# A change to a kernel

A Trainium2 kernel in Tile for eight cores. Each change is traced through the code before it is run; then its result is given, and at the end why.

## The reference

~~~python
import numpy as np
import jax
import jax.numpy as jnp
def _softmax(x, axis=-1):
    return jax.nn.softmax(x, axis=axis)
def _gelu(x):
    return jax.nn.gelu(x, approximate=True)
def _silu(x):
    return jax.nn.silu(x)
def _sigmoid(x):
    return jax.nn.sigmoid(x)
def _layernorm(x, axis=-1, eps=1e-05):
    m = jnp.mean(x, axis=axis, keepdims=True)
    v = jnp.var(x, axis=axis, keepdims=True)
    return (x - m) / jnp.sqrt(v + eps)
def _scatter_add(tgt, idx, src, axis=0):
    return tgt.at[idx].add(src)
def _segment_sum(src, seg, n):
    return jax.ops.segment_sum(src, seg, n)
kernel_name = 'mk_flamingo_gated_d1_seqx_r4_a6f72b'
def setup_float32(seed: int=0):
    np.random.seed(seed)
    _w = jnp.asarray
    def _rec_inputs():
        import jax
        import jax.numpy as jnp
        _rk = jax.random.key(0)
        x = -7.109e-05 + 0.9999 * jax.random.normal(jax.random.fold_in(_rk, 1), (4, 512, 512), jnp.float32)
        _lenS = 512 - jax.random.randint(jax.random.fold_in(_rk, 7), (4,), 0, max(1, 512 // 4) + 1, jnp.int32)
        _lenS2 = 512 - jax.random.randint(jax.random.fold_in(_rk, 8), (4,), 0, max(1, 512 // 4) + 1, jnp.int32)
        _ctx_512P = jax.random.normal(jax.random.fold_in(_rk, 11), (4, 16, 128), jnp.float32)
        _ctx_512c = jax.random.dirichlet(jax.random.fold_in(_rk, 511), 0.3 * jnp.ones((16,), jnp.float32), (4, 512))
        _ctx_512t = jnp.einsum('bsk,bkd->bsd', _ctx_512c, _ctx_512P)
        _ctx_512t = _ctx_512t * jax.lax.rsqrt(jnp.mean(jnp.square(_ctx_512t)) + 1e-12) * 0.953939
        ctx_512 = 2.81802e-05 + 1.00001 * (_ctx_512t + 0.3 * jax.random.normal(jax.random.fold_in(_rk, 611), (4, 512, 128), jnp.float32))
        _g = jax.random.normal(jax.random.fold_in(_rk, 9001), (2, 1), jnp.float32)
        _g = jnp.sign(_g) * jnp.maximum(jnp.abs(_g), 1.0) + (_g == 0) * 1.0
        g_xattn = _g[0]
        g_ffn = _g[1]
        return (x, ctx_512, g_xattn, g_ffn)
    x, ctx_512, g_xattn, g_ffn = _rec_inputs()
    def _L0_xattn_setup():
        import jax, jax.numpy as jnp
        import numpy as np
        EPS = 1e-06
        IMAGE_DIMS = 512
        key = jax.random.key(0)
        k1, k2, k3 = jax.random.split(key, 3)
        B, I, J, D = (16, 512, 512, 128)
        p = jax.random.normal(k1, (B, I, J), dtype=jnp.float32)
        k_v = jax.random.normal(k2, (B, J, D), dtype=jnp.float32)
        W_k = jax.random.normal(k3, (D, D), dtype=jnp.float32) * (1.0 / np.sqrt(D))
        b_k = jnp.zeros((D,), dtype=jnp.float32)
        ln_gamma = jnp.ones((J,), dtype=jnp.float32)
        ln_beta = jnp.zeros((J,), dtype=jnp.float32)
        return {'p': p, 'k_v': k_v, 'W_k': W_k, 'b_k': b_k, 'ln_gamma': ln_gamma, 'ln_beta': ln_beta}
    _L0_xattn_all = _L0_xattn_setup()
    _L0_xattn_in = {k: v for k, v in _L0_xattn_all.items() if k in ('W_k', 'b_k', 'ln_gamma', 'ln_beta')}
    del _L0_xattn_all
    def _L0_ffn_setup():
        import jax, jax.numpy as jnp
        import numpy as np
        B, S, H = (2, 256, 512)
        E, K, F = (8, 2, 352)
        N_SHARED = 2
        FS = F * N_SHARED
        ROUTED_SCALE = 1.0
        def _swiglu_mlp(x, wg, wu, wd):
            return jax.nn.silu(x @ wg.T) * (x @ wu.T) @ wd.T
        key = jax.random.key(0)
        ks = jax.random.split(key, 8)
        def w(k, shape, fan_in):
            return jax.random.normal(k, shape, jnp.float32) * (1.0 / np.sqrt(fan_in))
        return {'hidden_states': jax.random.normal(ks[0], (B, S, H), jnp.float32), 'gate_weight': w(ks[1], (E, H), H), 'w_gate': w(ks[2], (E, F, H), H), 'w_up': w(ks[3], (E, F, H), H), 'w_down': w(ks[4], (E, H, F), F), 'sw_gate': w(ks[5], (FS, H), H), 'sw_up': w(ks[6], (FS, H), H), 'sw_down': w(ks[7], (H, FS), FS)}
    _L0_ffn_all = _L0_ffn_setup()
    _L0_ffn_in = {k: v for k, v in _L0_ffn_all.items() if k in ('gate_weight', 'w_gate', 'w_up', 'w_down', 'sw_gate', 'sw_up', 'sw_down')}
    del _L0_ffn_all
    return {'x': x, 'ctx_512': ctx_512, 'g_xattn': g_xattn, 'g_ffn': g_ffn, 'L0_xattn_W_k': _L0_xattn_in['W_k'], 'L0_xattn_b_k': _L0_xattn_in['b_k'], 'L0_xattn_ln_gamma': _L0_xattn_in['ln_gamma'], 'L0_xattn_ln_beta': _L0_xattn_in['ln_beta'], 'L0_ffn_gate_weight': _L0_ffn_in['gate_weight'], 'L0_ffn_w_gate': _L0_ffn_in['w_gate'], 'L0_ffn_w_up': _L0_ffn_in['w_up'], 'L0_ffn_w_down': _L0_ffn_in['w_down'], 'L0_ffn_sw_gate': _L0_ffn_in['sw_gate'], 'L0_ffn_sw_up': _L0_ffn_in['sw_up'], 'L0_ffn_sw_down': _L0_ffn_in['sw_down']}
def reference_float32(x, ctx_512, g_xattn, g_ffn, L0_xattn_W_k, L0_xattn_b_k, L0_xattn_ln_gamma, L0_xattn_ln_beta, L0_ffn_gate_weight, L0_ffn_w_gate, L0_ffn_w_up, L0_ffn_w_down, L0_ffn_sw_gate, L0_ffn_sw_up, L0_ffn_sw_down):
    import jax
    import jax.numpy as jnp
    def _L0_xattn_ref(p, k_v, W_k, b_k, ln_gamma, ln_beta):
        import jax, jax.numpy as jnp
        import numpy as np
        EPS = 1e-06
        IMAGE_DIMS = 512
        kv = k_v @ W_k.T + b_k
        out = jnp.einsum('bij,bjd->bid', p, kv)
        scale = IMAGE_DIMS ** (-0.5)
        sim = jnp.einsum('bid,bjd->bij', out, kv) * scale
        mu = jnp.mean(sim, axis=-1, keepdims=True)
        var = jnp.var(sim, axis=-1, keepdims=True)
        sim = (sim - mu) * jax.lax.rsqrt(var + EPS) * ln_gamma + ln_beta
        attn = jax.nn.softmax(sim, axis=-1)
        return attn
    def _L0_ffn_ref(hidden_states, gate_weight, w_gate, w_up, w_down, sw_gate, sw_up, sw_down):
        import jax, jax.numpy as jnp
        import numpy as np
        B, S, H = (2, 256, 512)
        E, K, F = (8, 2, 352)
        N_SHARED = 2
        FS = F * N_SHARED
        ROUTED_SCALE = 1.0
        def _swiglu_mlp(x, wg, wu, wd):
            return jax.nn.silu(x @ wg.T) * (x @ wu.T) @ wd.T
        b, s, h = hidden_states.shape
        x = hidden_states.reshape(-1, h)
        T = x.shape[0]
        logits = x.astype(jnp.float32) @ gate_weight.astype(jnp.float32).T
        scores = jax.nn.softmax(logits, axis=-1)
        topk_w, topk_idx = jax.lax.top_k(scores, K)
        topk_w = topk_w / (jnp.sum(topk_w, axis=-1, keepdims=True) + 1e-20)
        topk_w = topk_w * ROUTED_SCALE
        cw = jnp.zeros((T, E), jnp.float32).at[jnp.arange(T)[:, None], topk_idx].add(topk_w)
        g = jax.nn.silu(jnp.einsum('th,efh->tef', x, w_gate)) * jnp.einsum('th,efh->tef', x, w_up)
        expert_out = jnp.einsum('tef,ehf->teh', g, w_down)
        y = jnp.einsum('te,teh->th', cw, expert_out).reshape(b, s, h)
        y = y + _swiglu_mlp(x, sw_gate, sw_up, sw_down).reshape(b, s, h)
        return y
    x = x + jnp.tanh(g_xattn[0]) * _L0_xattn_ref(_layernorm(x, axis=-1), ctx_512, L0_xattn_W_k, L0_xattn_b_k, L0_xattn_ln_gamma, L0_xattn_ln_beta)
    x = x + jnp.tanh(g_ffn[0]) * _L0_ffn_ref(_layernorm(x, axis=-1), L0_ffn_gate_weight, L0_ffn_w_gate, L0_ffn_w_up, L0_ffn_w_down, L0_ffn_sw_gate, L0_ffn_sw_up, L0_ffn_sw_down)
    return x
_drawn_inputs = setup_float32
def setup_float32(seed=0):
    import zlib
    import numpy as np
    out = dict(_drawn_inputs(seed))
    spreads = {'L0_xattn_b_k': (0.0, 2.0),
     'L0_xattn_ln_gamma': (1.0, 0.6),
     'L0_xattn_ln_beta': (0.0, 2.0)}
    factors = {'ctx_512': 3.975, 'L0_xattn_W_k': 8.0}
    for name, (base, spread) in spreads.items():
        noise = np.random.default_rng([zlib.crc32(name.encode()), seed]).standard_normal(out[name].shape)
        drawn = base * np.exp(spread * noise) if base else spread * noise
        out[name] = jnp.asarray(drawn.astype(out[name].dtype))
    for name, factor in factors.items():
        out[name] = (out[name] * factor).astype(out[name].dtype)
    return out
def setup_inputs():
    return {k: jnp.asarray(v).astype(jnp.bfloat16) for k, v in setup_float32(0).items()}
def reference(**inputs):
    out = reference_float32(**{k: v.astype(jnp.float32) for k, v in inputs.items()})
    return jax.tree.map(lambda v: v.astype(jnp.bfloat16), out)
~~~

## The kernel

This version passes the check below. Parts that the changes do not touch are left out, as marked.

~~~python
from concourse import bass, mybir
from concourse.libnrt import (
    PhysicalAddress,
    get_dma_mask_from_physical,
    logical_to_physical_core_id,
)
F32 = mybir.dt.float32
BF = mybir.dt.bfloat16
I32 = mybir.dt.int32
ALU = mybir.AluOpType
ACTF = mybir.ActivationFunctionType
AX = mybir.AxisListType
C8 = ("core_a", "core_b", "hbm")
E, CAP = 8, 128
ROUND = 128
FT = (128, 128, 96)
S512 = 512 ** -0.5
def input_shard_spec():
    return {
        "x": (("core_a", "core_b"), "hbm", None),
        "ctx_512": (("core_a", "core_b"), None, None),
        "L0_ffn_w_gate": (C8, None, None),
        "L0_ffn_w_up": (C8, None, None),
        "L0_ffn_w_down": (C8, None, None),
        "L0_ffn_sw_gate": ("hbm", ("core_a", "core_b")),
        "L0_ffn_sw_up": ("hbm", ("core_a", "core_b")),
        "L0_ffn_sw_down": (("core_a", "core_b"), "hbm"),
    }
def flat(ap):
    n = len(ap.shape) - 1
    names = " ".join("abcd"[:n])
    return ap.rearrange(f"p {names} -> p ({names})") if n > 1 else ap
def flat8(ap):
    n = len(ap.shape) - 2
    names = " ".join("abcd"[:n])
    return ap.rearrange(f"p r {names} -> p r ({names})") if n > 1 else ap
def kernel(tc, ins, outs):
    with tc.sbuf_pool(name="sb", bufs=1) as sb, tc.psum_pool(name="pm", bufs=1) as pmm, tc.manual_schedule():
        body(tc, ins, outs[0], sb, pmm)
def body(tc, ins, out, sb, pmm):
    nc = tc.nc
    V, S, G, PE, SP = nc.vector, nc.scalar, nc.gpsimd, nc.tensor, nc.sync
    def tile(shape, dt, name):
        return sb.tile(shape, dt, name=name)
    mm = [pmm.tile([128, 512], F32, name=f"mm{i}") for i in range(5)]
    tw = pmm.tile([128, 512], F32, name="tw")
    acc = [pmm.tile([128, 512], F32, name=f"acc{i}") for i in range(2)]
    turn = [0]
    def bank():
        turn[0] += 1
        return mm[turn[0] % 5]
    def bf(t):
        return t[:].bitcast(BF)
    x_sb = tile([128, 2, 512], BF, "x_sb")
# ... lines 55 to 61 left out
    sd_sb = tile([128, 352], BF, "sd_sb")
    wg_sb = tile([128, 3, 512], BF, "wg_sb")
    wu_sb = tile([128, 3, 512], BF, "wu_sb")
    wd_sb = tile([128, 4, 352], BF, "wd_sb")
# ... lines 66 to 68 left out
    SP.dma_start(out=su_sb[:], in_=ins["L0_ffn_sw_up"].rearrange("(p m) h -> p m h", m=4))
    SP.dma_start(out=gb[:, 0, :], in_=ins["L0_xattn_ln_gamma"][:].unsqueeze(0))
    SP.dma_start(out=gb[:, 1, :], in_=ins["L0_xattn_ln_beta"][:].unsqueeze(0))
    SP.dma_start(out=sd_sb[:], in_=ins["L0_ffn_sw_down"][:, :])
    for m in range(3):
        for dst, nm in ((wg_sb, "L0_ffn_w_gate"), (wu_sb, "L0_ffn_w_up")):
            SP.dma_start(out=dst[0:FT[m], m, :], in_=ins[nm][0, 128 * m:128 * m + FT[m], :])
    SP.dma_start(out=wd_sb[:], in_=ins["L0_ffn_w_down"][0].rearrange("(c p) f -> p c f", p=128))
    ident = tile([128, 128], BF, "ident")
    onesm = tile([128, 128], BF, "onesm")
# ... lines 79 to 86 left out
    iotab = tile([128, CAP], BF, "iotab")
    iotah = tile([128, 512], mybir.dt.float16, "iotah")
    gT = tile([128, 3, E * CAP], BF, "gT")
    yT = tile([128, 4, 512 + CAP], BF, "yT")
    xs = tile([128, 4, E * CAP], BF, "xs")
    mS = tile([128, 2, 352], BF, "mS")
    mSD = tile([128, 384], BF, "mSD")
    sb_su = tile([128, 3, 256], BF, "su")
    mG = [tile([128, 4, 2, fm], BF, f"mG{m}") for m, fm in enumerate(FT)]
    mD = [tile([128, 384], BF, f"mD{h}") for h in range(4)]
    aS = tile([128, 8, 2, 352], BF, "aS")
    aSD = tile([128, 8, 3, 128], BF, "aSD")
    aGt = [tile([128, 64 * fm + 128 - fm], BF, f"aG{m}") for m, fm in enumerate(FT)]
    aG = [t[:, 0:64 * fm].rearrange("p (r f) -> p r f", r=8) for t, fm in zip(aGt, FT)]
    aD = [tile([128, 8, 3, 128], BF, f"aD{h}") for h in range(4)]
    o_sb = tile([128, 4, 256], BF, "o_sb")
    o_all = tile([128, 4, 8, 256], BF, "o_all")
    V.memset(ident[:], 0.0)
    V.memset(nhalf[:], -0.5)
    V.memset(phalf[:], 0.5)
    V.memset(onesm[:], 1.0 / 512)
    V.memset(nonem[:], -1.0 / 512)
    V.memset(ones1[:], 1.0)
    V.memset(neg1[:], -1.0)
    V.memset(acc[0][96:128, 128:192], 0.0)
    V.memset(aGt[2][:, 64 * 96:], 0.0)
    for n in (3, 4, 1):
        V.memset(mm[n][:], 0.0)
    S.activation(warm[:], nhalf[:], ACTF.Exp)
    for n in (2, 0):
        S.activation(mm[n][:], nhalf[:, 0:1].to_broadcast([128, 512]), ACTF.Copy, scale=0.0)
    G.affine_select(out=ident[:], in_=ident[:], compare_op=ALU.not_equal, fill=1.0, base=0,
                    pattern=[[-1, 128]], channel_multiplier=1)
    G.dma_start(out=w_sb[:], in_=ins["L0_xattn_W_k"][:, :])
    G.dma_start(out=gx[:, 0:1], in_=ins["g_xattn"][:].unsqueeze(0).to_broadcast([128, 1]))
    G.dma_start(out=gx[:, 1:2], in_=ins["g_ffn"][:].unsqueeze(0).to_broadcast([128, 1]))
    G.dma_start(out=gw_sb[:], in_=ins["L0_ffn_gate_weight"][:, :])
    pieces = [(flat(mS[:]), flat8(aS[:]))] + [(flat(mG[m][:]), aG[m]) for m in range(3)] + \
        [(mD[h][:], flat8(aD[h][:])) for h in range(2)] + [(mSD[:], flat8(aSD[:]))] + \
        [(mD[h][:], flat8(aD[h][:])) for h in range(2, 4)]
    with tc.collective(replica_groups=[list(range(8))], shared_outs=[a for _, a in pieces] + [o_all[:]],
                       sems=len(pieces) + 6) as cc:
        def gather(n):
            m_, a_ = pieces[n]
            inc = cc.remote_dma_broadcast_einops(a_, m_, remote_sem=cc.sems[n], repeat="R p f -> S p R f")
            cc.wait_inc(cc.sems[n], inc, acquire=[a_])
        for _ in range(17):
            PE.matmul(acc[1][:, 0:128], onesm[:], ones1[:], start=True, stop=True)
        xT = tile([128, 4, 256], BF, "xT")
        p_x = [bf(bank()), bf(bank())]
        xv = x_sb[:].rearrange("p i (q m) -> p i m q", m=4)
        def x_T(u):
            for m in range(2):
                for i in range(2):
                    PE.transpose(p_x[u][:, m * 256 + i * 128:m * 256 + i * 128 + 128], xv[:, i, 2 * u + m, :], ident[:])
            (S.copy, V.tensor_copy)[u](xT[:, 2 * u:2 * u + 2, :].rearrange("p a b -> p (a b)"), p_x[u][:, 0:512])
        p_mean = bank()
        for m in range(4):
# ... lines 145 to 162 left out
        st = [tile([128, 6], F32, f"st{i}") for i in range(2)]
        mv = [tile([128, 2], F32, f"mv{i}") for i in range(2)]
        epsb = [tile([128, 1], F32, f"epsb{i}") for i in range(2)]
        m2 = [tile([128, 1], F32, f"m2{i}") for i in range(2)]
        nb = [tile([128, 1], F32, f"nb{i}") for i in range(2)]
        x_T(1)
        p_u, p_ac = mm[0], acc[0]
        PE.matmul(p_ac[:], a_sb[:], ctxcT[:], start=True, stop=True)
        acT = tile([128, 512], BF, "acT")
        V.tensor_copy(acT[:], p_ac[:])
        ngam, nbet = tile([128, 512], BF, "ngam"), mm[2]
        for m in range(4):
            PE.matmul(p_u[:, 0:256], ctxc[:, m, :], xT[:, m, :], start=(m == 0), stop=(m == 3))
        uT = tile([128, 256], BF, "uT")
        S.copy(uT[:], p_u[:, 0:256])
        p = bf(tw)
        for q, t in enumerate((sg_sb, su_sb)):
            for m in range(4):
                o = q * 352 + m * 88
                PE.transpose(p[:, o:o + 88], t[:, m, :], ident[0:88, 0:88])
        S.copy(mS[:].rearrange("c q (p m) -> c q m p", m=4), p[:, 0:704].rearrange("c (q m p) -> c q m p", q=2, m=4))
        gather(0)
        PE.matmul(mm[1][:], neg1[:], gb[:, 0, :], start=True, stop=True)
        S.copy(ngam[:], mm[1][:])
        def stats(i):
            V.bn_aggr(mv[i][:], st[i][:])
            V.tensor_scalar(epsb[i][:], mv[i][:, 1:2], 1e-5, 512e-6, ALU.add, ALU.mult)
        V.bn_stats(st[0][:], x_sb[:, 0, :])
        stats(0)
        V.bn_stats(st[1][:], x_sb[:, 1, :])
        stats(1)
        acTg = tile([128, 512], BF, "acTg")
        V.tensor_tensor(acTg[:], p_ac[:], ngam[:], ALU.mult)
        def gate_up_T(m, t):
            fm = FT[m]
            p = bf(t)
            for k in range(4):
                for q, w in enumerate((wg_sb, wu_sb)):
                    o = (k * 2 + q) * fm
                    PE.transpose(p[:, o:o + fm], w[0:fm, m, k * 128:(k + 1) * 128], ident[0:fm, 0:fm])
            return flat(mG[m][:]), p[:, 0:8 * fm]
        def down_T(src, dst, t, o):
            p = bf(t)
            for m, fm in enumerate(FT):
                PE.transpose(p[0:fm, o + m * 128:o + (m + 1) * 128], src[:, 128 * m:128 * m + fm], ident[:])
            return dst[:], p[:, o:o + 384]
        p_s = [mm[3], mm[4]]
        p_g = [mm[1], mm[0]]
        p_w = mm[3]
        turn[0] = 0
        def spin(n, t=p_w):
            for _ in range(n):
                PE.matmul(t[:], a_sb[:], acT[:], start=True, stop=True)
        def sims(t, w):
            for i in range(2):
                PE.matmul(t[i][:], uT[:, i * 128:(i + 1) * 128], w[:], start=True, stop=True)
        sims(p_s, acT)
        PE.matmul(nbet[:], neg1[:], gb[:, 1, :], start=True, stop=True)
        dG = [gate_up_T(m, (acc[1], tw)[m]) for m in range(2)]
        sims(p_g, acTg)
        dG.append(gate_up_T(2, acc[0]))
        zt = [tile([128, 512], F32, f"zt{i}") for i in range(2)]
        ssq = [tile([128, 1], F32, f"ssq{i}") for i in range(2)]
        sd = [tile([128, 1], F32, f"sd{i}") for i in range(2)]
        r = [tile([128, 1], F32, f"r{i}") for i in range(2)]
        for i in range(2):
            S.activation(xs[:, i, 0:512], p_s[i][:], ACTF.Square, scale=S512, accum_out=ssq[i][:])
        tg = tile([128, 2], F32, "tg")
        S.activation(tg[:], gx[:], ACTF.Tanh)
        tgx, tgf = tg[:, 0:1], tg[:, 1:2]
        for i in range(2):
            G.tensor_tensor(ssq[i][:], ssq[i][:], epsb[i][:], ALU.add)
            G.tensor_tensor(sd[i][:], ssq[i][:], phalf[:], ALU.pow)
            S.activation(zt[i][:], nbet[:], ACTF.Identity, scale=sd[i][:])
        V.tensor_copy(dG[0][0][:, 0:512], dG[0][1][:, 0:512])
        V.reciprocal(r[0][:], sd[0][:])
        V.tensor_copy(dG[0][0][:, 512:1024], dG[0][1][:, 512:1024])
        gather(1)
        for i in range(2):
            V.scalar_tensor_tensor(m2[i][:], tgx, 1.0 / 512, mv[i][:, 0:1], ALU.mult, ALU.add)
        for i in range(2):
            V.tensor_scalar(nb[i][:], m2[i][:], -S512, None, ALU.mult)
        G.affine_select(out=utri[:], in_=ones1[:], compare_op=ALU.is_gt, fill=0.0, base=0,
                        pattern=[[1, 128]], channel_multiplier=-1)
        G.iota(iota[:], pattern=[[1, 512]], base=0, channel_multiplier=0, allow_small_or_imprecise_dtypes=True)
        G.tensor_scalar_add(iotab[:], iota[:, 0:CAP], 1.0)
        G.tensor_copy(iotah[:], iota[:])
        ex = [tile([128, 512], F32, f"ex{i}") for i in range(2)]
# ... lines 251 to 261 left out
        def top(i):
            V.tensor_tensor_reduce(zt[i][:], p_g[i][:], zt[i][:], r[i][:], 3.0e38, ALU.add, ALU.min, nmx[i][:])
            S.activation(ex[i][:], zt[i][:], ACTF.Exp, scale=-1.0, bias=nmx[i][:], accum_out=sm[i][:])
        def ratio(i):
            V.reciprocal(rs[i][:], sm[i][:])
            V.tensor_mul(rs[i][:], rs[i][:], tgx)
        def residual(i):
            V.scalar_tensor_tensor(x2[:, i, :], ex[i][:], rs[i][:], x_sb[:, i, :], ALU.mult, ALU.add)
        def square(i):
            S.activation(xs[:, 2 + i, 0:512], x2[:, i, :], ACTF.Square, scale=S512, bias=nb[i][:], accum_out=var[i][:])
        def rstd(i):
            G.tensor_scalar(r2[i][:], var[i][:], 1e-5, None, ALU.add)
            G.tensor_tensor(r2[i][:], r2[i][:], nhalf[:], ALU.pow)
        def norm(i):
            V.tensor_scalar(xhi[:, i, :], x2[:, i, :], m2[i][:], r2[i][:], ALU.subtract, ALU.mult)
        def norm32(i):
            S.activation(ex[i][:], x2[:, i, :], ACTF.Identity, scale=r2[i][:], bias=nm[i][:])
        def shift(i):
            V.scalar_tensor_tensor(nm[i][:], m2[i][:], -1.0, r2[i][:], ALU.mult, ALU.mult)
        p_h = [bf(bank()), bf(bank())]
        def xhi_T(i):
            for k in range(4):
                PE.transpose(p_h[i][:, k * 128:(k + 1) * 128], xhi[:, i, k * 128:(k + 1) * 128], ident[:])
        def xh_evac(i):
            V.tensor_copy(xhT[:, :, i * 128:(i + 1) * 128],
                          p_h[i][:, 0:512].rearrange("p (k t) -> p k t", k=4))
        dD = [down_T(wd_sb[:, h, :], mD[h], acc[1], 384 * h) for h in range(2)]
        spin(4)
        top(0)
        V.reciprocal(r[1][:], sd[1][:])
        top(1)
        dSD = down_T(sd_sb, mSD, mm[2], 512)
        ratio(0)
        residual(0)
        square(0)
        spin(8)
        ratio(1)
        residual(1)
        square(1)
        V.tensor_copy(*dG[1])
        dD += [down_T(wd_sb[:, 2 + h, :], mD[2 + h], tw, 384 * h) for h in range(2)]
        gwT = tile([128, 4, 8], BF, "gwT")
        p_gw = bf(tw)[:, 1024 - 32:1024]
        for k in range(4):
            PE.transpose(p_gw[:, k * 8:(k + 1) * 8], gw_sb[:, k * 128:(k + 1) * 128], ident[0:8, 0:8])
        rstd(0)
        rstd(1)
        gather(2)
        shift(0)
        norm(0)
        xhi_T(0)
        norm32(0)
        S.copy(*dSD)
        xh_evac(0)
        shift(1)
        norm(1)
        norm32(1)
        S.activation(warm[:], var[1][:], ACTF.Silu)
        G.memset(gT[96:128, 2, :], 0.0)
        for h in range(4):
            G.memset(yT[:, h, :], 0.0)
        gs = tile([128, 6, 256], BF, "gs")
        aSDv = aSD[:].rearrange("p (c s) t h -> p s t c h", s=2)
        sl = [tile([128, 512], BF, f"sl{i}") for i in range(4)]
        nsl = [0]
        su = sb_su
        def silu(pg, rows):
            nsl[0] = (nsl[0] + 1) % 4
            o = sl[nsl[0]][0:rows, 0:pg.shape[1]]
            S.activation(o, pg[0:rows, :], ACTF.Silu)
            return o
        def shared(ft, i, between=None):
            n = FT[ft]
            b = bank()
            for q in range(2):
                if q and between:
                    between()
                for half in range(2):
                    o = q * 256 + half * 128
                    for k in range(4):
                        PE.matmul(b[0:n, o:o + 128], aS[:, 2 * k + half, q, ft * 128:ft * 128 + n],
                                  xhT[:, k, i * 128:(i + 1) * 128], start=(k == 0), stop=(k == 3))
            s_ = silu(b[:, 0:256], n)
            o = gs[0:n, 2 * ft:2 * ft + 2, i * 128:(i + 1) * 128]
            u = b[0:n, 256:512]
            eng = V
            if i == 1:
                S.copy(su[0:n, ft, :], u)
                u, eng = su[0:n, ft, :], G
            return lambda: eng.tensor_tensor(o, s_.rearrange("p (a b) -> p a b", a=2),
                                             u.rearrange("p (a b) -> p a b", a=2), ALU.mult)
        p_l = bf(bank())
        def xlo_T(i):
            for k in range(4):
                PE.transpose(p_l[:, i * 512 + k * 128:i * 512 + (k + 1) * 128], xlo[:, i, k * 128:(k + 1) * 128],
                             ident[:])
        def low(i):
            V.tensor_tensor(xlo[:, i, :], ex[i][:], xhi[:, i, :], ALU.subtract)
# ... lines 360 to 364 left out
        xh_evac(1)
        xlo_T(1)
        V.tensor_copy(xlT[:].rearrange("p k (i t) -> p i k t", i=2), p_l.rearrange("p (i k t) -> p i k t", i=2, k=4))
        V.tensor_copy(flat(gwT[:]), p_gw)
        mul10 = shared(1, 0)
        mul00()
        S.copy(*dG[2])
        gather(3)
        p_lg = acc[1][:, 400:416]
        for i in range(2):
            for n, src in enumerate((xhT, xlT)):
                for k in range(4):
                    PE.matmul(p_lg[:, i * 8:i * 8 + 8], src[:, k, i * 128:(i + 1) * 128], gwT[:, k, :],
                              start=(n == 0 and k == 0), stop=(n == 1 and k == 3))
        mul20 = shared(2, 0)
        lg = tile([128, 2, 8], F32, "lg")
        V.tensor_copy(flat(lg[:]), p_lg)
        m8 = tile([128, 2, 8], F32, "m8")
        i8 = tile([128, 2, 8], mybir.dt.uint32, "i8")
# ... lines 384 to 388 left out
        es = els[:, 0]
        iota8 = iota[:, 0:8].unsqueeze(1).unsqueeze(1).to_broadcast([128, 2, 2, 8])
        pick = i8[:, :, 0:2].rearrange("p i s -> p s i").unsqueeze(3).to_broadcast([128, 2, 2, 8])
        for q, op in enumerate((ALU.is_equal, ALU.is_gt)):
            V.tensor_tensor(els[:, q], iota8, pick, op)
# ... lines 394 to 397 left out
        th = tile([128, 2, 8], F32, "th")
        S.activation(flat(th[:]), flat(dd[:]), ACTF.Tanh, scale=0.5)
        mul10()
        p_pos = acc[1][:, 416:448]
        def positions():
            PE.matmul(p_pos[:, 0:8], utri[:], mx2[:, 0, 0, :], start=True, stop=True)
            PE.matmul(p_pos[:, 8:16], ones1[:], mx2[:, 0, 0, :], start=True, stop=False)
            PE.matmul(p_pos[:, 8:16], utri[:], mx2[:, 1, 0, :], start=False, stop=True)
            for i in range(2):
                PE.matmul(p_pos[:, 16:32], ones1[:], mx2[:, i].rearrange("p a b -> p (a b)"),
                          start=(i == 0), stop=(i == 1))
        mul01 = shared(0, 1, positions)
        mul11 = shared(1, 1)
        P = tile([128, 2, 8, CAP], BF, "P")
        pc = p_pos[:, 0:16].rearrange("p (i e) -> p i e", i=2)
        pmb = tile([128, 2, 8], BF, "pmb")
        V.scalar_tensor_tensor(pmb[:], pc, 1.0, mx2[:, :, 0, :], ALU.add, ALU.mult)
        pmf = tile([128, 8], F32, "pmf")
        V.scalar_tensor_tensor(pmf[:], pc[:, 1, :], 1.0, mx2[:, 1, 0, :], ALU.add, ALU.mult)
        tab = tile([1, 24], I32, "tab")
        V.tensor_scalar(tab[:, 0:8], p_pos[0:1, 16:24], 1.0, float(ROUND), ALU.max, ALU.min)
        S.copy(*dD[0])
        S.copy(*dD[1])
        for i, hf in ((0, 0), (1, 0), (0, 1)):
            if hf:
                mul20()
            V.tensor_tensor(P[:, i, 4 * hf:4 * hf + 4], iotab[:].unsqueeze(1).to_broadcast([128, 4, CAP]),
                            pmb[:, i, 4 * hf:4 * hf + 4].unsqueeze(2).to_broadcast([128, 4, CAP]), ALU.is_equal)
        for e in range(4, 8):
            G.tensor_scalar(P[:, 1, e, :], iotab[:], pmf[:, e:e + 1], None, ALU.is_equal)
        pos = tile([128, 32], F32, "pos")
        over = tile([1, 1], F32, "over")
        pv = pos[:, 0:16].rearrange("p (i e) -> p i e", i=2)
        el = tile([128, 2, 8], F32, "el")
        hm = tile([128, 2, 8], F32, "hm")
        gather(4)
        gather(5)
        mul01()
        mul11()
# ... lines 437 to 463 left out
        def gate_up(m, hf, by_pool=False):
            fm = FT[m]
            pg, pu = bank(), bank()
            for q, dst in enumerate((pg, pu)):
                for ee in range(4):
                    e = 4 * hf + ee
                    for k in range(4):
                        w0 = ((e * 4 + k) * 2 + q) * fm
                        PE.matmul(dst[:, ee * CAP:(ee + 1) * CAP].shape_from_register(srs[e]),
                                  aGt[m][:, w0:w0 + 128],
                                  xs[:, k, e * CAP:(e + 1) * CAP].shape_from_register(srs[e]),
                                  start=(k == 0), stop=(k == 3), skip_group_check=True)
            s_ = silu(pg, fm)
            o = gT[0:fm, m, hf * 512:(hf + 1) * 512]
            if by_pool:
                u = sb_su[0:fm, 0:2, :].rearrange("p a b -> p (a b)")
                S.copy(u, pu[0:fm, :])
                G.tensor_tensor(o, s_[0:fm, :], u, ALU.mult)
            else:
                V.tensor_tensor(o, s_[0:fm, :], pu[0:fm, :], ALU.mult)
        Wm = tile([128, 2, 512], BF, "Wm")
        wab = [zt[i // 2][:].bitcast(BF)[:, 512 * (i % 2):512 * (i % 2) + 512] for i in range(4)]
        def weigh(i):
            for s in range(2):
                V.tensor_scalar(wab[2 * i + s], iotah[:], gp[:, s, i:i + 1], wm[:, s, i:i + 1],
                                        ALU.is_equal, ALU.mult)
        def weigh_add(i):
            G.tensor_add(Wm[:, i, :], wab[2 * i], wab[2 * i + 1])
        pm2 = tile([128, 2, 8], BF, "pm2")
        wt = tile([128, 2, 2, 8], F32, "wt")
        def second_round(ba, bb):
            bas = xlT[:, :, 0:128]
            gas = xlT[:, 0:3, 128:256]
            P2 = P[:, :, 0, :]
            V.tensor_scalar_add(pm2[:], pmb[:], -float(ROUND))
            V.tensor_tensor(wt[:].rearrange("p s i e -> p (s i) e"), es[:].rearrange("p s i e -> p (s i) e"),
                            wv[:].rearrange("p s i -> p (s i)").unsqueeze(2).to_broadcast([128, 4, 8]), ALU.mult)
            V.tensor_tensor(wt[:, 0], wt[:, 0], wt[:, 1], ALU.add)
            with tc.For_i(0, 8, 1) as e:
                V.tensor_tensor(P2, iotab[:].unsqueeze(1).to_broadcast([128, 2, CAP]),
                                pm2[:, :, bass.ds(e, 1)].to_broadcast([128, 2, CAP]), ALU.is_equal)
                for k in range(4):
                    for i in range(2):
                        PE.matmul(ba[:, k * CAP:(k + 1) * CAP], xhi[:, i, k * 128:(k + 1) * 128], P2[:, i, :],
                                  start=(i == 0), stop=(i == 1), skip_group_check=True)
                V.tensor_copy(bas, ba[:].rearrange("p (k n) -> p k n", k=4))
                for m, fm in enumerate(FT):
                    for q, t in enumerate((ba, bb)):
                        for k in range(4):
                            PE.matmul(t[0:fm, m * CAP:(m + 1) * CAP],
                                      aGt[m][:, bass.ds(e * (8 * fm) + (k * 2 + q) * fm, fm)], bas[:, k, :],
                                      start=(k == 0), stop=(k == 3), skip_group_check=True)
                for r, c0, c1 in ((128, 0, 2), (96, 2, 3)):
                    S.activation(sl[0][0:r, c0 * CAP:c1 * CAP], ba[0:r, c0 * CAP:c1 * CAP], ACTF.Silu)
                    V.tensor_tensor(gas[0:r, c0:c1, :],
                                    sl[0][0:r, c0 * CAP:c1 * CAP].rearrange("p (m n) -> p m n", n=CAP),
                                    bb[0:r, c0 * CAP:c1 * CAP].rearrange("p (m n) -> p m n", n=CAP), ALU.mult)
                for h in range(4):
                    for m, fm in enumerate(FT):
                        PE.matmul(ba[:, h * 128:(h + 1) * 128], gas[0:fm, m, :],
                                  aD[h][0:fm, bass.ds(e, 1), m, :], start=(m == 0), stop=(m == 2),
                                  skip_group_check=True)
                V.tensor_copy(xlo[:, 0, :], ba[:])
                V.tensor_tensor(P2, P2, wt[:, 0, :, bass.ds(e, 1)].to_broadcast([128, 2, CAP]), ALU.mult)
                for i in range(2):
                    PE.transpose(bf(bb)[:, i * 128:(i + 1) * 128], P2[:, i, :], ident[:])
                V.tensor_copy(xlo[:, 1, 0:256], bf(bb)[:, 0:256])
                for i, t in enumerate((ba, bb)):
                    PE.matmul(t[:], xlo[:, 1, i * 128:(i + 1) * 128], xlo[:, 0, :], start=True, stop=True)
                    V.scalar_tensor_tensor(x2[:, i, :], t[:], tgf, x2[:, i, :], ALU.mult, ALU.add)
        y = tile([128, 4, 512], BF, "y")
        WT = tile([128, 4, 256], BF, "WT")
        def down(h, hf):
            p_y = bank()
            for ee in range(4):
                e = 4 * hf + ee
                for m in range(3):
                    PE.matmul(p_y[:, ee * CAP:(ee + 1) * CAP].shape_from_register(srs[e]),
                              aD[h][:, e, m, :],
                              gT[:, m, e * CAP:(e + 1) * CAP].shape_from_register(srs[e]),
                              start=(m == 0), stop=(m == 2), skip_group_check=True)
            return p_y
        def pack(h, hf, p_y, ees=range(4)):
            for ee in ees:
                e = 4 * hf + ee
                (V.tensor_copy, S.copy)[h % 2](yT[:, h, bass.ds(offs[h % 2][e], CAP)],
                                               p_y[:, ee * CAP:(ee + 1) * CAP])
        def unpack(h):
            p = bf(tw if h == 2 else bank())[:, 0:512]
            for s in range(4):
                PE.transpose(p[:, s * 128:(s + 1) * 128], yT[:, h, s * 128:(s + 1) * 128], ident[:])
            (V.tensor_copy, S.copy, S.copy, V.tensor_copy)[h](y[:, :, h * 128:(h + 1) * 128], p.rearrange("p (s t) -> p s t", s=4))
        def combine(h, rows=(0, 1)):
            for i in rows:
                for s in range(4):
                    PE.matmul(acc[i][:, h * 128:(h + 1) * 128], WT[:, s, i * 128:(i + 1) * 128],
                              y[:, s, h * 128:(h + 1) * 128], start=False, stop=(s == 3), skip_group_check=True)
        def finish(c, rows=(0, 1)):
            for i in rows:
                V.scalar_tensor_tensor(o_sb[:, 2 * c + i, :], acc[i][:, c * 256:(c + 1) * 256], tgf,
                                       x2[:, i, c * 256:(c + 1) * 256], ALU.mult, ALU.add)
        def shared_down(c, rows=(0, 1)):
            for i in rows:
                for t in range(6):
                    n = FT[t // 2]
                    PE.matmul(acc[i][:, c * 256:(c + 1) * 256], gs[0:n, t, i * 128:(i + 1) * 128],
                              aSDv[0:n, t % 2, t // 2, 2 * c:2 * c + 2], start=(t == 0 and c == 0), stop=False,
                              skip_group_check=True)
        z8 = tile([128, 2], F32, "z8")
        den = tile([128, 2], F32, "den")
        wv = tile([128, 2, 2], F32, "wv")
        t1 = tile([128, 2, 2, 8], F32, "t1")
        t2 = tile([128, 2, 2, 8], F32, "t2")
# ... lines 577 to 581 left out
        V.tensor_mul(el[:], el[:], hm[:])
        V.tensor_tensor(t1[:, 0], es[:, 0], pv, ALU.mult)
        V.tensor_reduce(z8[:], el[:], AX.X, ALU.add)
        V.tensor_tensor(t1[:, 1], es[:, 1], pv, ALU.mult)
        V.scalar_tensor_tensor(den[:], z8[:], 1e-20, el[:, :, 1], ALU.mult, ALU.add)
        V.tensor_tensor(t2[:].rearrange("p a b e -> p (a b) e"), es[:].rearrange("p a b e -> p (a b) e"),
                        pos[:, 24:32].unsqueeze(1).to_broadcast([128, 4, 8]), ALU.mult)
        gate_up(1, 0, True)
        S.copy(*dD[2])
        S.copy(*dD[3])
        gather(7)
        V.tensor_scalar_add(den[:], den[:], 1.0)
        V.tensor_reduce(lp[:], t1[:], AX.X, ALU.add)
        V.reciprocal(wv[:, 0, :], den[:])
        V.tensor_reduce(op[:], t2[:], AX.X, ALU.add)
        V.tensor_mul(wv[:, 1, :], wv[:, 0, :], el[:, :, 1])
        V.tensor_add(gp[:], lp[:], op[:])
        V.scalar_tensor_tensor(wm[:], lp[:], float(ROUND), wv[:], ALU.is_lt, ALU.mult)
        weigh(0)
        gate_up(0, 1)
        weigh(1)
        weigh_add(0)
        gate_up(1, 1, True)
        weigh_add(1)
        gather(8)
        _, flag = nc.values_load_multi_w_load_instructions(
            tab[0:1, 16:17], min_val=0, max_val=1, skip_runtime_bounds_check_because="the result of a comparison")
        offs = []
        for eng in (mybir.EngineType.DVE, mybir.EngineType.Activation):
            _, o = nc.values_load_multi_w_load_instructions(
                tab[0:1, 8:16], engines=[eng], min_val=0, max_val=512,
                skip_runtime_bounds_check_because="prefix sums of at most 512 assignments")
            offs.append(o)
        gate_up(2, 0)
        gate_up(2, 1)
        p00 = down(0, 0)
        p10 = down(1, 0)
        p01 = down(0, 1)
        p11 = down(1, 1)
        p_wt = bf(tw)
        for s in range(4):
            for i in range(2):
                PE.transpose(p_wt[:, s * 256 + i * 128:s * 256 + (i + 1) * 128], Wm[:, i, s * 128:(s + 1) * 128],
                             ident[:])
        pack(0, 0, p00)
        pack(1, 0, p10)
        pack(0, 1, p01)
        pack(1, 1, p11)
        V.tensor_copy(flat(WT[:]), p_wt)
        with tc.If(flag[0] != 0, preferred_fallthrough_block=False):
            second_round(mm[(turn[0] + 4) % 5], tw)
        shared_down(0, (0,))
        unpack(0)
        shared_down(0, (1,))
        unpack(1)
        combine(0)
        p20 = down(2, 0)
        pack(2, 0, p20, (0,))
        combine(1)
        finish(0)
        pack(2, 0, p20, (1, 2, 3))
        p21 = down(2, 1)
        p30 = down(3, 0)
        p31 = down(3, 1)
        pack(3, 0, p30)
        pack(2, 1, p21)
        pack(3, 1, p31)
        shared_down(1)
        unpack(2)
        unpack(3)
        for i in range(2):
            combine(2, (i,))
            combine(3, (i,))
        finish(1)
# ... lines 656 to 658 left out
        for arm in tc.SwitchCoreId([mybir.EngineType.Pool, mybir.EngineType.SP]):
# ... lines 660 to 664 left out
            for j, (n, r) in enumerate(parts):
                s = cc.sems[len(pieces) + j]
                if me:
                    cc.remote_dma(o_all[r, n, me], o_sb[r, n], remote_sem=s, pid=to.pnc, routing_id=to.rid,
                                  dma_engine_mask=get_dma_mask_from_physical(here, phys[0]))
                else:
                    if j % 2 == 0 and n != 3:
                        for i in range(2):
# ... lines 673 to 678 left out
~~~

## The check

Each version is built for the chip and then run in the instruction-level simulator with its race detector on. The run must end, and the outputs must be finite and agree with the reference within bounds. A version can fail by a data race, a semaphore race, a deadlock, NaN or inf, wrong values, a read of memory that it has not written, or a refusal by the build. The simulator fills memory that was never written with NaN and refuses most reads of bytes that still belong to an earlier tile. Tile gives a tile its slot at its first write; tiles of one tag take their slots in the order in which the code first writes them, while other ready work may be reordered; a deadlock over slots is found when the kernel is built.

## Change 1, to the kernel above

~~~diff
--- before.py
+++ after.py
@@ -90,15 +90,17 @@
     yT = tile([128, 4, 512 + CAP], BF, "yT")
     xs = tile([128, 4, E * CAP], BF, "xs")
     mS = tile([128, 2, 352], BF, "mS")
-    mSD = tile([128, 384], BF, "mSD")
+    mSD = tile([128, 2, 128], BF, "mSD")
+    mT = tile([96, 5, 128], BF, "mT")
     sb_su = tile([128, 3, 256], BF, "su")
     mG = [tile([128, 4, 2, fm], BF, f"mG{m}") for m, fm in enumerate(FT)]
-    mD = [tile([128, 384], BF, f"mD{h}") for h in range(4)]
+    mD = tile([128, 4, 2, 128], BF, "mD")
     aS = tile([128, 8, 2, 352], BF, "aS")
-    aSD = tile([128, 8, 3, 128], BF, "aSD")
+    aSD = tile([128, 8, 2, 128], BF, "aSD")
+    aT = tile([128, 8, 5, 128], BF, "aT")
     aGt = [tile([128, 64 * fm + 128 - fm], BF, f"aG{m}") for m, fm in enumerate(FT)]
     aG = [t[:, 0:64 * fm].rearrange("p (r f) -> p r f", r=8) for t, fm in zip(aGt, FT)]
-    aD = [tile([128, 8, 3, 128], BF, f"aD{h}") for h in range(4)]
+    aD = [tile([128, 8, 2, 128], BF, f"aD{h}") for h in range(4)]
     o_sb = tile([128, 4, 256], BF, "o_sb")
     o_all = tile([128, 4, 8, 256], BF, "o_all")
     V.memset(ident[:], 0.0)
@@ -121,9 +123,10 @@
     G.dma_start(out=gx[:, 0:1], in_=ins["g_xattn"][:].unsqueeze(0).to_broadcast([128, 1]))
     G.dma_start(out=gx[:, 1:2], in_=ins["g_ffn"][:].unsqueeze(0).to_broadcast([128, 1]))
     G.dma_start(out=gw_sb[:], in_=ins["L0_ffn_gate_weight"][:, :])
+    G.memset(aT[96:128].rearrange("p r t h -> p (r t h)").bitcast(F32), 0.0)
     pieces = [(flat(mS[:]), flat8(aS[:]))] + [(flat(mG[m][:]), aG[m]) for m in range(3)] + \
-        [(mD[h][:], flat8(aD[h][:])) for h in range(2)] + [(mSD[:], flat8(aSD[:]))] + \
-        [(mD[h][:], flat8(aD[h][:])) for h in range(2, 4)]
+        [(flat(mT[:]), flat8(aT[0:96]))] + [(flat(mD[:, h]), flat8(aD[h][:])) for h in range(2)] + \
+        [(flat(mSD[:]), flat8(aSD[:]))] + [(flat(mD[:, h]), flat8(aD[h][:])) for h in range(2, 4)]
     with tc.collective(replica_groups=[list(range(8))], shared_outs=[a for _, a in pieces] + [o_all[:]],
                        sems=len(pieces) + 6) as cc:
         def gather(n):
@@ -183,7 +186,6 @@
         S.copy(mS[:].rearrange("c q (p m) -> c q m p", m=4), p[:, 0:704].rearrange("c (q m p) -> c q m p", q=2, m=4))
         gather(0)
         PE.matmul(mm[1][:], neg1[:], gb[:, 0, :], start=True, stop=True)
-        S.copy(ngam[:], mm[1][:])
         def stats(i):
             V.bn_aggr(mv[i][:], st[i][:])
             V.tensor_scalar(epsb[i][:], mv[i][:, 1:2], 1e-5, 512e-6, ALU.add, ALU.mult)
@@ -191,8 +193,6 @@
         stats(0)
         V.bn_stats(st[1][:], x_sb[:, 1, :])
         stats(1)
-        acTg = tile([128, 512], BF, "acTg")
-        V.tensor_tensor(acTg[:], p_ac[:], ngam[:], ALU.mult)
         def gate_up_T(m, t):
             fm = FT[m]
             p = bf(t)
@@ -201,11 +201,14 @@
                     o = (k * 2 + q) * fm
                     PE.transpose(p[:, o:o + fm], w[0:fm, m, k * 128:(k + 1) * 128], ident[0:fm, 0:fm])
             return flat(mG[m][:]), p[:, 0:8 * fm]
-        def down_T(src, dst, t, o):
+        def down_T(src, t, o):
             p = bf(t)
             for m, fm in enumerate(FT):
                 PE.transpose(p[0:fm, o + m * 128:o + (m + 1) * 128], src[:, 128 * m:128 * m + fm], ident[:])
-            return dst[:], p[:, o:o + 384]
+        def down_evac(t, o, n, two, three):
+            v = bf(t)[:, o:o + 384 * n].rearrange("p (n m c) -> p n m c", n=n, m=3)
+            S.copy(two, v[:, :, 0:2, :])
+            S.copy(three, v[0:96, :, 2, :])
         p_s = [mm[3], mm[4]]
         p_g = [mm[1], mm[0]]
         p_w = mm[3]
@@ -217,16 +220,21 @@
             for i in range(2):
                 PE.matmul(t[i][:], uT[:, i * 128:(i + 1) * 128], w[:], start=True, stop=True)
         sims(p_s, acT)
+        ssq = [tile([128, 1], F32, f"ssq{i}") for i in range(2)]
+        def sumsq(i):
+            S.activation(xs[:, i, 0:512], p_s[i][:], ACTF.Square, scale=S512, accum_out=ssq[i][:])
+        sumsq(0)
+        S.copy(ngam[:], mm[1][:])
+        sumsq(1)
+        acTg = tile([128, 512], BF, "acTg")
+        V.tensor_tensor(acTg[:], p_ac[:], ngam[:], ALU.mult)
         PE.matmul(nbet[:], neg1[:], gb[:, 1, :], start=True, stop=True)
         dG = [gate_up_T(m, (acc[1], tw)[m]) for m in range(2)]
         sims(p_g, acTg)
         dG.append(gate_up_T(2, acc[0]))
         zt = [tile([128, 512], F32, f"zt{i}") for i in range(2)]
-        ssq = [tile([128, 1], F32, f"ssq{i}") for i in range(2)]
         sd = [tile([128, 1], F32, f"sd{i}") for i in range(2)]
         r = [tile([128, 1], F32, f"r{i}") for i in range(2)]
-        for i in range(2):
-            S.activation(xs[:, i, 0:512], p_s[i][:], ACTF.Square, scale=S512, accum_out=ssq[i][:])
         tg = tile([128, 2], F32, "tg")
         S.activation(tg[:], gx[:], ACTF.Tanh)
         tgx, tgf = tg[:, 0:1], tg[:, 1:2]
@@ -236,12 +244,9 @@
             S.activation(zt[i][:], nbet[:], ACTF.Identity, scale=sd[i][:])
         V.tensor_copy(dG[0][0][:, 0:512], dG[0][1][:, 0:512])
         V.reciprocal(r[0][:], sd[0][:])
-        V.tensor_copy(dG[0][0][:, 512:1024], dG[0][1][:, 512:1024])
-        gather(1)
         for i in range(2):
-            V.scalar_tensor_tensor(m2[i][:], tgx, 1.0 / 512, mv[i][:, 0:1], ALU.mult, ALU.add)
-        for i in range(2):
-            V.tensor_scalar(nb[i][:], m2[i][:], -S512, None, ALU.mult)
+            G.tensor_scalar(m2[i][:], tgx, 1.0 / 512, mv[i][:, 0:1], ALU.mult, ALU.add)
+            G.tensor_scalar(nb[i][:], m2[i][:], -S512, None, ALU.mult)
         G.affine_select(out=utri[:], in_=ones1[:], compare_op=ALU.is_gt, fill=0.0, base=0,
                         pattern=[[1, 128]], channel_multiplier=-1)
         G.iota(iota[:], pattern=[[1, 512]], base=0, channel_multiplier=0, allow_small_or_imprecise_dtypes=True)
@@ -285,12 +290,15 @@
         def xh_evac(i):
             V.tensor_copy(xhT[:, :, i * 128:(i + 1) * 128],
                           p_h[i][:, 0:512].rearrange("p (k t) -> p k t", k=4))
-        dD = [down_T(wd_sb[:, h, :], mD[h], acc[1], 384 * h) for h in range(2)]
+        for h in range(2):
+            down_T(wd_sb[:, h, :], acc[1], 384 * h)
         spin(4)
         top(0)
         V.reciprocal(r[1][:], sd[1][:])
+        V.tensor_copy(dG[0][0][:, 512:1024], dG[0][1][:, 512:1024])
+        gather(1)
         top(1)
-        dSD = down_T(sd_sb, mSD, mm[2], 512)
+        down_T(sd_sb, mm[2], 512)
         ratio(0)
         residual(0)
         square(0)
@@ -299,7 +307,8 @@
         residual(1)
         square(1)
         V.tensor_copy(*dG[1])
-        dD += [down_T(wd_sb[:, 2 + h, :], mD[2 + h], tw, 384 * h) for h in range(2)]
+        for h in range(2):
+            down_T(wd_sb[:, 2 + h, :], tw, 384 * h)
         gwT = tile([128, 4, 8], BF, "gwT")
         p_gw = bf(tw)[:, 1024 - 32:1024]
         for k in range(4):
@@ -311,7 +320,7 @@
         norm(0)
         xhi_T(0)
         norm32(0)
-        S.copy(*dSD)
+        down_evac(mm[2], 512, 1, mSD[:].unsqueeze(1), mT[:, 4:5, :])
         xh_evac(0)
         shift(1)
         norm(1)
@@ -322,6 +331,7 @@
             G.memset(yT[:, h, :], 0.0)
         gs = tile([128, 6, 256], BF, "gs")
         aSDv = aSD[:].rearrange("p (c s) t h -> p s t c h", s=2)
+        aTv = aT[:, :, 4, :].rearrange("p (c s) h -> p s c h", s=2)
         sl = [tile([128, 512], BF, f"sl{i}") for i in range(4)]
         nsl = [0]
         su = sb_su
@@ -368,6 +378,7 @@
         V.tensor_copy(flat(gwT[:]), p_gw)
         mul10 = shared(1, 0)
         mul00()
+        down_evac(tw, 0, 2, mD[:, 2:4], mT[:, 2:4, :])
         S.copy(*dG[2])
         gather(3)
         p_lg = acc[1][:, 400:416]
@@ -416,8 +427,7 @@
         V.scalar_tensor_tensor(pmf[:], pc[:, 1, :], 1.0, mx2[:, 1, 0, :], ALU.add, ALU.mult)
         tab = tile([1, 24], I32, "tab")
         V.tensor_scalar(tab[:, 0:8], p_pos[0:1, 16:24], 1.0, float(ROUND), ALU.max, ALU.min)
-        S.copy(*dD[0])
-        S.copy(*dD[1])
+        down_evac(acc[1], 0, 2, mD[:, 0:2], mT[:, 0:2, :])
         for i, hf in ((0, 0), (1, 0), (0, 1)):
             if hf:
                 mul20()
@@ -521,7 +531,8 @@
                 for h in range(4):
                     for m, fm in enumerate(FT):
                         PE.matmul(ba[:, h * 128:(h + 1) * 128], gas[0:fm, m, :],
-                                  aD[h][0:fm, bass.ds(e, 1), m, :], start=(m == 0), stop=(m == 2),
+                                  aT[0:fm, bass.ds(e, 1), h, :] if m == 2 else aD[h][0:fm, bass.ds(e, 1), m, :],
+                                  start=(m == 0), stop=(m == 2),
                                   skip_group_check=True)
                 V.tensor_copy(xlo[:, 0, :], ba[:])
                 V.tensor_tensor(P2, P2, wt[:, 0, :, bass.ds(e, 1)].to_broadcast([128, 2, CAP]), ALU.mult)
@@ -539,7 +550,7 @@
                 e = 4 * hf + ee
                 for m in range(3):
                     PE.matmul(p_y[:, ee * CAP:(ee + 1) * CAP].shape_from_register(srs[e]),
-                              aD[h][:, e, m, :],
+                              aT[:, e, h, :] if m == 2 else aD[h][:, e, m, :],
                               gT[:, m, e * CAP:(e + 1) * CAP].shape_from_register(srs[e]),
                               start=(m == 0), stop=(m == 2), skip_group_check=True)
             return p_y
@@ -562,11 +573,12 @@
             for i in rows:
                 V.scalar_tensor_tensor(o_sb[:, 2 * c + i, :], acc[i][:, c * 256:(c + 1) * 256], tgf,
                                        x2[:, i, c * 256:(c + 1) * 256], ALU.mult, ALU.add)
-        def shared_down(c, rows=(0, 1)):
+        def shared_down(c, rows=(0, 1), ts=range(6)):
             for i in rows:
-                for t in range(6):
+                for t in ts:
                     n = FT[t // 2]
                     PE.matmul(acc[i][:, c * 256:(c + 1) * 256], gs[0:n, t, i * 128:(i + 1) * 128],
+                              aTv[0:n, t % 2, 2 * c:2 * c + 2] if t > 3 else
                               aSDv[0:n, t % 2, t // 2, 2 * c:2 * c + 2], start=(t == 0 and c == 0), stop=False,
                               skip_group_check=True)
         z8 = tile([128, 2], F32, "z8")
@@ -587,8 +599,6 @@
         V.tensor_tensor(t2[:].rearrange("p a b e -> p (a b) e"), es[:].rearrange("p a b e -> p (a b) e"),
                         pos[:, 24:32].unsqueeze(1).to_broadcast([128, 4, 8]), ALU.mult)
         gate_up(1, 0, True)
-        S.copy(*dD[2])
-        S.copy(*dD[3])
         gather(7)
         V.tensor_scalar_add(den[:], den[:], 1.0)
         V.tensor_reduce(lp[:], t1[:], AX.X, ALU.add)
@@ -604,6 +614,7 @@
         gate_up(1, 1, True)
         weigh_add(1)
         gather(8)
+        gather(9)
         _, flag = nc.values_load_multi_w_load_instructions(
             tab[0:1, 16:17], min_val=0, max_val=1, skip_runtime_bounds_check_because="the result of a comparison")
         offs = []
@@ -632,21 +643,22 @@
             second_round(mm[(turn[0] + 4) % 5], tw)
         shared_down(0, (0,))
         unpack(0)
+        unpack(1)
         shared_down(0, (1,))
-        unpack(1)
         combine(0)
-        p20 = down(2, 0)
-        pack(2, 0, p20, (0,))
         combine(1)
         finish(0)
-        pack(2, 0, p20, (1, 2, 3))
+        p20 = down(2, 0)
         p21 = down(2, 1)
+        pack(2, 0, p20)
+        shared_down(1, (0,), range(3))
         p30 = down(3, 0)
         p31 = down(3, 1)
         pack(3, 0, p30)
         pack(2, 1, p21)
         pack(3, 1, p31)
-        shared_down(1)
+        shared_down(1, (0,), range(3, 6))
+        shared_down(1, (1,))
         unpack(2)
         unpack(3)
         for i in range(2):
~~~

### Trace

1. The hunks in order.
- Tiles: `mSD` becomes [128, 2, 128]. `mT` [96, 5, 128] and `aT` [128, 8, 5, 128] are new. `mD` is one tile [128, 4, 2, 128], and `aSD` and `aD[h]` lose their third block.
- A Pool memset of `aT[96:128]` is added. `pieces` grows from 9 to 10, with `mT` at index 4.
- `S.copy(ngam...)` and the `acTg` product move below `sims(p_s, acT)`. The two Square activations move up as `sumsq`.
- `down_T` loses its destination. `down_evac` makes two ScalarE copies per call.
- `m2` and `nb` move from VectorE to Pool.
- The second half-copy of `dG[0]` (bank `acc[1]`) and `gather(1)` move from before the Pool setup to after `V.reciprocal(r[1][:], sd[1][:])`.
- Evacuations: `mm[2]` to `mSD` and `mT[4]`; `tw` to `mD[2:4]` and `mT[2:4]`, earlier than before; `acc[1]` to `mD[0:2]` and `mT[0:2]`.
- Readers: `second_round`, `down` and `shared_down` take the third block from `aT`/`aTv`.
- `gather(9)` is added, and the tail order of `unpack`, `down`, `pack` and `shared_down` changes.

2. SBUF bytes per partition. `mSD` -256, `mT` +1280, `mD` -1024 (3072 to 2048), `aSD` -2048, `aT` +10240, `aD` -8192. The sum is 0, so no space is added.

3. Does every piece get one gather after its source is written? Indices are 0 `mS`, 1 to 3 `mG`, 4 `mT`, 5 and 6 `mD[0:2]`, 7 `mSD`, 8 and 9 `mD[2:4]`. Printed calls are 0, 1, 2, 3, 4, 5, 7, 8, 9. Call 6 is not printed and must lie in lines 437 to 463, as it did before. `mT[4]` is written by the `mm[2]` evacuation, `mT[2:4]` by the `tw` one after `mul00()`, and `mT[0:2]` by the `acc[1]` one after `tab`. All three stand before `gather(4)`. Semaphores are `len(pieces) + 6`, so the final transfers shift with the list. This closes.

4. Shapes of `down_evac`. With n=2, `v` is [128, 2, 3, 128]. `v[:, :, 0:2, :]` is [128, 2, 2, 128], matching `mD[:, 2:4]`. `v[0:96, :, 2, :]` is [96, 2, 128], matching `mT[:, 2:4, :]`. With n=1, `mSD[:].unsqueeze(1)` is [128, 1, 2, 128] and `mT[:, 4:5, :]` is [96, 1, 128]. ScalarE may read PSUM at any element-aligned address, so bf16 offset 512 is legal. These shapes close.

5. Who writes rows 96 to 127 of `aT`, read by `aT[:, e, h, :]` in `down`? The gather fills only `aT[0:96]`. The Pool memset covers 96 to 127 as 2560 fp32 words, all 8·5·128 bf16 elements, in SBUF. The matching rows of `gT` are zeroed by `G.memset(gT[96:128, 2, :], 0.0)`. The product is 0·0, so no NaN arises.

6. Indices of `aTv`. `aSDv[.., t % 2, t // 2, ..]` for t = 4, 5 used block 2; `aTv[0:n, t % 2, 2 * c:2 * c + 2]` uses block 4 of `aT`, which is the shared `sd` third, with the same `(c s)` split and n = 96. Both are [96, 2, 128]. For h = 0..3, `aT[:, e, h, :]` is block h, filled from `wd_sb[:, h, :]`. This closes.

7. The moved `ngam` copy. `mm[1]` is written by `neg1` times `gb[:, 0, :]` and is next overwritten by `sims(p_g, acTg)`, which follows the `acTg` product. `sims(p_s, acT)` writes only `mm[3]` and `mm[4]`. `p_ac` is `acc[0]`, next written by `gate_up_T(2, acc[0])`, later. The order holds.

8. Pool `m2` and `nb`. The operands are `tg`, `mv` and `m2`, all SBUF, so the ban on Pool touching PSUM does not apply. The value is tgx/512 + mean as before. `tg` and `mv` are written earlier, and the readers `square`, `norm` and `shift` come later.

9. The moved half-copy of `dG[0]`. `dG = [gate_up_T(m, (acc[1], tw)[m]) for m in range(2)]` puts m = 0 in `acc[1]`. With fm = 128, `o = (k * 2 + q) * fm` runs over 0, 128, ..., 896, so the whole bank, 1024 bf16 columns, is filled. Columns 512 to 639 are k=2 gate and 640 to 767 are k=2 up; 768 to 1023 are k=3.
The first half, `[:, 0:512]`, is still copied early. The second is now copied after `top(0)`. Does anything write `acc[1]` in between?

10. It does. Before `spin(4)` stands `down_T(wd_sb[:, h, :], acc[1], 384 * h)` for h = 0, 1. For h = 0 the transposes go to columns 0, 128 and 256. For h = 1, o = 384: columns 384 to 511, 512 to 639, and 640 to 767 (rows 0 to 95). Only afterwards in the code does `V.tensor_copy(dG[0][0][:, 512:1024], dG[0][1][:, 512:1024])` read columns 512 to 1023.
Before the change, this copy stood ahead of both `down_T` calls, and the write had to wait for it. Now the tracked relation runs the other way: the copy is ordered after the transposes it follows. The overwrite is therefore ordered, not a race, and the copy gets the wrong bytes.

11. What the copy takes. Columns 512 to 639 hold the transposed `wd_sb[:, 1, 128:256]`, and 640 to 767 hold, in rows 0 to 95, transposed `wd_sb[:, 1, 256:352]`. Rows 96 to 127 of 640 to 767 still hold the up weights. Columns 768 to 1023 are untouched. By the Trainium skill's PSUM page, a transpose of 2-byte elements overwrites and never accumulates, so the earlier gate/up data is replaced, not summed. All bytes are finite and written, so neither NaN nor an unwritten read results.

12. Does the wrong data reach the output? `gather(1)` follows the copy and sends `mG[0]` to every core's `aG[0]`. `gate_up(0, hf)` uses `aGt[0]` at `w0 = ((e * 4 + k) * 2 + q) * fm`; for k = 2 both q read the replaced blocks. So, for every expert, gate and up of hidden features 0 to 127 of 352 lose a quarter of their contraction (nearly all of it for up) to unrelated weights. Those weights are of similar size, about 1/sqrt(352) against 1/sqrt(512). No later line rewrites `mG[0]`. The routed sum is multiplied by `tgf`, with |g_ffn| at least 1 and so tanh at least 0.76 in size, and is added into the output. The error is an appreciable share of the routed term, far above bf16 rounding.

13. Remaining evacuations. `tw` is refilled by `down_T` after `V.tensor_copy(*dG[1])`, and its new evacuation comes after the `p_gw` copy from columns 992 to 1023; 0 to 767 are disjoint. `acc[1]` columns 0 to 767 in bf16 are fp32 0 to 383, and `p_lg` and `p_pos` start at 400. The `mm[2]` block 512 to 895 does not meet `p_h[1]` in 0 to 511.

14. The tail. With t the turn before `down(0, 0)`, `unpack(0)` and `unpack(1)` take t+5 and t+6, `p20` t+7, `p21` t+8, `p30` t+9, `p31` t+10 (the bank of t+5) and `unpack(3)` t+11 (the bank of t+6). Each reuse follows its evacuation in the code. `pack(2, 0)` precedes `pack(2, 1)`, so overlapping 128-column writes still land in expert order. Splitting `shared_down(1)` into t = 0..2 and 3..5 leaves `start` false for c = 1, and row 0's sum is unchanged.

15. Weighing. Gather indices, `aT` rows and tail order close. The fault of steps 9 to 12 is met on every schedule: the second half of `mG[0]` is read from `acc[1]` after `down_T` has replaced columns 512 to 767. It is ordered and finite, so the forecast is a run that ends with an output off the reference.

Verdict before the run: it gives wrong values (chance of passing: 3 in 100).

### Result

The version gave wrong values.

~~~text
AssertionError: relative error 2.071843e-01 > 2e-2
assert 0.2071843011998617 < 0.02
~~~

## Trying a fix

Steps 9 to 12 found it: `mG[0]` takes columns 512 to 767 of `acc[1]` after `down_T` replaced them, so every expert's gate and up products are wrong, hence 0.207 against 0.02. `down_T` into `acc[1]` must follow that copy; moving it leaves the copy after `top(0)`.

~~~diff
--- before.py
+++ after.py
@@ -291,6 +291,4 @@
             V.tensor_copy(xhT[:, :, i * 128:(i + 1) * 128],
                           p_h[i][:, 0:512].rearrange("p (k t) -> p k t", k=4))
-        for h in range(2):
-            down_T(wd_sb[:, h, :], acc[1], 384 * h)
         spin(4)
         top(0)
@@ -298,4 +296,6 @@
         V.tensor_copy(dG[0][0][:, 512:1024], dG[0][1][:, 512:1024])
         gather(1)
+        for h in range(2):
+            down_T(wd_sb[:, h, :], acc[1], 384 * h)
         top(1)
         down_T(sd_sb, mm[2], 512)
~~~

The copy now reads the gate and up transposes in all of `acc[1]`, and the `down_T` writes wait for it. Their evacuation stays far later, and `p_lg` and `p_pos` use other columns. No tile, bank turn or gather count changes. Neither `spin(4)` nor `top(0)` needs the moved transposes, so no cycle arises. The other moved evacuations closed in the trace; the remaining risk is an error hidden by the wrong values, or one in the left-out lines. Chance of passing: 90 in 100.

The patched version passed the check.

The run confirms the order of the copy and the two `down_T` calls; it was not made on a chip. The patch cures the fault and keeps the change's late copy. The two sets of transposes now wait for that copy, which VectorE makes after the reduction in `top(0)`. "reads the gate and up transposes in all of `acc[1]`" is false: this copy takes columns 512 to 1023, and an earlier one takes 0 to 511. No other printed place needs mending.

## Why change 1 failed

The rule comes from the tracked dependences: conflicting accesses to one tile keep the order in which the code writes them, so a read moved below an overwrite gets the new bytes. A chip would also be harmed, because the same program order computes the same wrong weights (not run).

The trace in hindsight. Steps 9 to 12 decided it: the columns of `dG[0]`, the overwrite by `down_T` for h = 1, and the path through `gather(1)` to `gate_up(0, hf)`.

Step 12 overstates one phrase: "lose a quarter of their contraction (nearly all of it for up)". Gate loses the whole k = 2 quarter; up loses 96 of that block's 128 rows, so 96 of 512, under a fifth. In step 13 only `p_lg` starts at 400; `p_pos` starts at 416, which is also past 383, so nothing turns on it.

Step 3 rested on left-out lines for `gather(6)`. The patched version leaves them as they were and passes, which supports the inference. Its pass also bears out the `aT` rows, the Pool `m2` and the tail order for this check.

To carry over. When an evacuation of a PSUM bank is moved later, list every write to that bank between its old and new place, and compare the column ranges with those still to be read.
